# A change to a kernel

A Trainium2 kernel in raw Bass. Each change is traced through the code before it is run; then its result is given, and at the end why.

## The inputs

From the reference program:

~~~python
kernel_name = 'mk_seq_preln_d2_jaxref_r8_0fda52'
~~~

The reference program's inputs, by name, type and shape:

~~~text
L0_attn_x: float32 [2, 1024, 128]
L0_attn_norm_attn_w: float32 [128]
L0_attn_Wq: float32 [128, 128]
L0_attn_Wk: float32 [128, 32]
L0_attn_Wv: float32 [128, 32]
L0_attn_Wo: float32 [128, 128]
L0_attn_qn_w: float32 [8]
L0_attn_kn_w: float32 [8]
L0_attn_ssm_norm_w: float32 [128]
L0_attn_Wx: float32 [128, 320]
L0_attn_Wdt: float32 [64, 128]
L0_attn_bdt: float32 [128]
L0_attn_A_log: float32 [128, 128]
L0_attn_Dp: float32 [128]
L0_attn_Wsel: float32 [128, 128]
L0_attn_bsel: float32 [128]
L0_attn_sel_gate: float32 [128]
L0_attn_Wimp: float32 [128, 128]
L0_attn_bimp: float32 [128]
L0_attn_Wg: float32 [128, 128]
L0_attn_bg: float32 [128]
L0_attn_Wout: float32 [128, 128]
L0_attn_norm_ffn_w: float32 [128]
L0_attn_W1: float32 [128, 1024]
L0_attn_W2: float32 [512, 128]
L0_ffn_scores: float32 [512, 8]
L0_ffn_expert_weights: float32 [512, 2]
L0_ffn_expert_indices: int32 [512, 2]
L0_ffn_w1: float32 [8, 128, 512]
L0_ffn_w2: float32 [8, 512, 128]
L0_ffn_bias: float32 [128]
L1_attn_W_dq: float32 [32, 128]
L1_attn_W_uq: float32 [128, 32]
L1_attn_W_dkv: float32 [32, 128]
L1_attn_W_uk: float32 [128, 32]
L1_attn_W_uv: float32 [128, 32]
L1_attn_W_o: float32 [128, 128]
L1_ffn_w_r1: float32 [128, 32]
L1_ffn_b_r1: float32 [32]
L1_ffn_w_r2: float32 [32, 8]
L1_ffn_b_r2: float32 [8]
L1_ffn_w_h1: float32 [128, 32]
L1_ffn_b_h1: float32 [32]
L1_ffn_w_h2: float32 [32, 1]
L1_ffn_b_h2: float32 [1]
L1_ffn_expert_w1: float32 [8, 256, 64]
L1_ffn_expert_b1: float32 [8, 64]
L1_ffn_expert_w2: float32 [8, 64, 384]
L1_ffn_expert_b2: float32 [8, 384]
L1_ffn_w_s1: float32 [256, 64]
L1_ffn_b_s1: float32 [64]
L1_ffn_w_s2: float32 [64, 384]
L1_ffn_b_s2: float32 [384]
L1_ffn_shared_weight: float32 []
L1_ffn_w_f1: float32 [128, 256]
L1_ffn_b_f1: float32 [256]
L1_ffn_w_f2: float32 [256, 128]
L1_ffn_b_f2: float32 [128]
L1_ffn_integration_weight: float32 [128]
L1_ffn_mu: float32 [128]
~~~

## The kernel

This version passes the check below. Parts that the changes do not touch are left out, as marked.

~~~python
import numpy as np
import concourse.bass as bass
from concourse import mybir
from contextlib import ExitStack, contextmanager
F32 = mybir.dt.float32
BF16 = mybir.dt.bfloat16
I32 = mybir.dt.int32
ALU = mybir.AluOpType
ACT = mybir.ActivationFunctionType
AX = mybir.AxisListType
D = 128
BATCH, SEQ = 2, 1024
T = BATCH * SEQ
BLK = 512
NBLK = T // BLK
TILE = 128
NT = T // TILE
HEADS, KV, HD = 16, 4, 8
GROUPS = 4
N_STATE = 128
R_DT = 64
FF0 = 512
EXPERTS = 8
# ... lines 24 to 48 left out
        self.bank = [pairs[i // 2][:, i % 2, :] for i in range(8)]
# ... lines 50 to 53 left out
        self.hn = self.sb("hn", [128, T])
    def sb(self, name, shape, dt=F32, ctx=None):
        return (ctx or self.ctx).enter_context(self.nc.sbuf_tensor(name, shape, dt))
    def sem(self, name):
        s = self.sem_ctx.enter_context(self.nc.semaphore(name))
        self.sems.append(s)
        return s
# ... lines 61 to 80 left out
    def m(self, name, rows=128, lo=0, n=None):
        o = MOFF[name] + lo
        return self.mats[0:rows, o:o + (MATS[name] - lo if n is None else n)]
    def m_at(self, name, rows, cols=None):
# ... lines 85 to 87 left out
    def c(self, name, rows=128):
        return self.c_at(name, slice(0, rows))
# ... lines 90 to 94 left out
    def link(ins):
        n[0] += 1
        ins.then_inc(sem, 1)
        eng.wait_ge(sem, n[0])
# ... lines 99 to 101 left out
def sl(i, w=BLK):
    return slice(i * w, (i + 1) * w)
def normalise(k, tag, src, ncols, outs, groups=1, eps=1e-5, centre=None):
# ... lines 105 to 107 left out
    with ExitStack() as ctx:
        sq = k.sb(f"{tag}_sq", [128, ncols], ctx=ctx)
# ... lines 110 to 193 left out
def attention(k, tag, q_lin, k_lin, k_heads, v, causal, attn_t, front, units, tok=None, residual=False):
    nc = k.nc
    scale = float(HD) ** -0.5
# ... lines 197 to 200 left out
    KROWS = MROW + 3
# ... lines 202 to 204 left out
    RING = 3
    with ExitStack() as ctx:
# ... lines 207 to 245 left out
        places, done, spent = [], 0, 0
        for place in range(2 * NE):
# ... lines 248 to 252 left out
            done = upto
# ... lines 254 to 275 left out
        normed = k.sem(f"{tag}_normed")
# ... lines 277 to 290 left out
        with nc.Block() as block:
# ... lines 292 to 366 left out
            def _(pe):
                def kj(j):
                    return 0 if shared else j
                def max_unit(i, n):
# ... lines 371 to 375 left out
                    for lo in range(0, w, BLK):
# ... lines 377 to 382 left out
                        ins = nc.tensor.matmul(out[:, lo:hi], lhs, rhs, start=True, stop=not diag)
                        if diag:
                            ins = nc.tensor.matmul(out[:, w - TILE:w], ident_b[:, :], mask_qk[:, :], start=False,
# ... lines 386 to 396 left out
                def exp_unit(i, s):
# ... lines 398 to 402 left out
                    for jj in range(2):
# ... lines 404 to 408 left out
                        ins = nc.tensor.matmul(out[:, c0:BLK], ka[i % RING][0:KROWS, kj(j), sl(kt, TILE)],
                                               qa[i % RING][0:KROWS, j, qb * BLK + c0:(qb + 1) * BLK], start=True,
                                               stop=not diag)
                        if diag:
                            ins = nc.tensor.matmul(out[:, c0:c0 + TILE], ident_b[:, :], mask_kq[:, :],
# ... lines 414 to 492 left out
            def _(act):
# ... lines 494 to 502 left out
                def body(i):
                    for s in range(NE):
# ... lines 505 to 507 left out
                        for jj in range(2):
                            act.wait_ge(exp_scored, 2 * (NE * i + s) + jj + 1)
                            nc.scalar.activation(probs[s % 4][:, jj, c0:BLK], scores_exp[jj][:, c0:BLK], ACT.Exp,
                                                 scale=scale).then_inc(probs_ready, 1)
# ... lines 512 to 544 left out
                def link(ins, value, sem=own_dve):
                    ins.then_inc(sem, 1)
                    dve.wait_ge(sem, value)
# ... lines 548 to 603 left out
def products(k, tag, steps):
# ... lines 605 to 614 left out
    with nc.Block() as block:
        @block.tensor
        def _(pe):
            for n, (_, mms, _) in enumerate(steps):
# ... lines 619 to 621 left out
                for rows, cols, lhs, rhs, first, last in mms:
                    ins = nc.tensor.matmul(k.bank[n % 8][rows, cols], lhs, rhs, start=first, stop=last)
# ... lines 624 to 630 left out
def one(lhs, rhs, rows=slice(0, 128), cols=slice(0, BLK)):
    return [(rows, cols, lhs, rhs, True, True)]
class HybridFront:
# ... lines 634 to 650 left out
        self.y0 = k.sb("norm_guess", [128, BLK], ctx=ctx)
        self.ya = k.sb("norm_step", [128, BLK], ctx=ctx)
# ... lines 653 to 659 left out
        self.fold_made = k.sem("front_fold_made")
        self.fold_copied = k.sem("front_fold_copied")
# ... lines 662 to 691 left out
        self.part_ready = [[k.sem(f"front_part_ready{h}{p}") for p in range(3)] for h in range(2)]
# ... lines 693 to 748 left out
        bank, wc = k.bank, self.wc
        def c(b, n):
            pe.wait_ge(self.x_in[b // 2], 16)
            nc.tensor.matmul(bank[n][:, :], k.m("center"), k.x[:, sl(b)], start=True, stop=True)\
                .then_inc(self.c_made, 1)
# ... lines 754 to 849 left out
    def scalar_first(self, act):
        k, nc = self.k, self.k.nc
        bank = k.bank
        link = linker(act, self.own_act)
# ... lines 854 to 874 left out
        def highs(h):
# ... lines 876 to 880 left out
            nc.scalar.copy(self.kparts[0][rows, :], self.k_main[rows, :]).then_inc(self.part_ready[h][0], 1)
        def middles(h, rest):
            for i, b in enumerate((2 * h, 2 * h + 1)):
                act.wait_ge(rest, i + 1)
                nc.scalar.copy(self.qparts[1][:, sl(b)], self.q_rest[b]).then_inc(self.part_ready[h][1], 1)
            act.wait_ge(rest, 3)
            rows = sl(h, 64)
            nc.scalar.copy(self.kparts[1][rows, :], self.k_rest[rows, :]).then_inc(self.part_ready[h][1], 1)
# ... lines 889 to 891 left out
        act.wait_ge(self.fold_copied, 1)
        nc.scalar.copy(self.wkt[:, :], bank[4][0:32, 320:448]).then_inc(self.kturn_copied, 1)
# ... lines 894 to 902 left out
    def scalar_second(self, act):
# ... lines 904 to 906 left out
        nc.scalar.copy(self.rs_tok[:, :], k.bank[5][:, 0:NT]).then_inc(self.rs_copied, 1)
        self.middles(1, self.rest_second)
    def vector_first(self, dve):
        k, nc = self.k, self.k.nc
        bank = k.bank
        link = linker(dve, self.own_dve)
# ... lines 913 to 939 left out
        def newton(h, n):
            rows = sl(h, 64)
            ya, y0 = self.ya[rows, :], self.y0[rows, :]
            dve.wait_ge(self.y0_ready, h + 1)
            link(nc.vector.scalar_tensor_tensor(ya, bank[n][rows, :], k.c_at("stat_eps", rows), y0, ALU.add, ALU.mult))
            link(nc.vector.scalar_tensor_tensor(ya, ya, -0.5, y0, ALU.mult, ALU.mult))
            nc.vector.scalar_tensor_tensor(self.rall[rows, :], ya, 1.5, y0, ALU.add, ALU.mult)\
                .then_inc(self.rall_ready, 1)
# ... lines 948 to 958 left out
        rows = slice(0, 64)
# ... lines 960 to 964 left out
        dve.wait_ge(self.fold_made, 1)
        nc.vector.tensor_copy(self.wc[:, :], bank[4][:, 0:320]).then_inc(self.fold_copied, 1)
# ... lines 967 to 979 left out
        for b in (0, 1):
            dve.wait_ge(self.unit_ready, b + 1)
            dve.wait_ge(self.part_ready[0][0], b + 1)
# ... lines 983 to 985 left out
        dve.wait_ge(self.part_ready[0][0], 3)
        nc.vector.tensor_tensor(self.k_rest[rows, :], self.k_main[rows, :], self.kparts[0][rows, :], ALU.subtract)\
            .then_inc(self.rest_first, 1)
        for b in (0, 1):
            dve.wait_ge(self.rest_first, b + 1)
            dve.wait_ge(self.part_ready[0][1], b + 1)
            nc.vector.tensor_tensor(self.qparts[2][:, sl(b)], self.q_rest[b], self.qparts[1][:, sl(b)], ALU.subtract)\
                .then_inc(self.part_ready[0][2], 1)
        dve.wait_ge(self.rest_first, 3)
        dve.wait_ge(self.part_ready[0][1], 3)
        nc.vector.tensor_tensor(self.kparts[2][rows, :], self.k_rest[rows, :], self.kparts[1][rows, :], ALU.subtract)\
            .then_inc(self.part_ready[0][2], 1)
# ... lines 998 to 1037 left out
def prepare_scan(k, d, ctx, hc, rall, bt, ct, b_turned, x_turned, xparts, sel, onehot, a_neg):
# ... lines 1039 to 1062 left out
    hn_ready = k.sem("prep_hn")
# ... lines 1064 to 1066 left out
    rest_ready = k.sem("prep_rest")
# ... lines 1068 to 1075 left out
    NB = NBLK
    order = [(what, b) for what in ("dr", "z", "sel") for b in range(NB)]
# ... lines 1078 to 1088 left out
    with nc.Block() as block:
        @block.tensor
        def _(pe):
            def product(what, b):
# ... lines 1093 to 1097 left out
                if what == "dr":
                    pe.wait_ge(xn_ready, NB if b == 0 else b + 1)
                    ins = nc.tensor.matmul(out[0:R_DT, :], k.m("Wx", lo=0, n=R_DT), x, start=True, stop=True)
                elif what == "z":
                    pe.wait_ge(dr_ready, b + 1)
                    pe.wait_ge(ones_set, 1)
                    ins = nc.tensor.matmul(out[:, :], k.m("Wdt", R_DT + 1), dr[:, sl(b)], start=True, stop=True)
                elif what == "sel":
                    ins = nc.tensor.matmul(out[:, :], k.m("Wsel"), x, start=True, stop=True)
                elif what == "B":
                    ins = nc.tensor.matmul(out[:, :], k.m("Wx", lo=R_DT, n=N_STATE), x, start=True, stop=True)
                elif what == "C":
                    ins = nc.tensor.matmul(out[:, :], k.m("Wx", lo=R_DT + N_STATE, n=N_STATE), x, start=True, stop=True)
                elif what == "imp":
                    pe.wait_ge(xg_ready, b + 1)
                    ins = nc.tensor.matmul(out[:, :], k.m("Wimp"), xg[:, sl(b)], start=True, stop=True)
                elif what == "g":
                    ins = nc.tensor.matmul(out[:, :], k.m("Wg"), xg[:, sl(b)], start=True, stop=True)
                elif what == "r1":
                    rows = sl(b, 32)
                    ins = nc.tensor.matmul(out[:, :], k.m_at("spread_1", rows).to_broadcast([32, 128]), rall[rows, :],
                                           start=True, stop=True)
                else:
# ... lines 1121 to 1125 left out
                    for j in range(4):
                        ins = nc.tensor.transpose(out[:, sl(j, TILE)], src[:, sl(4 * b + j, TILE)], k.m("ident"))
                ins.then_inc(made, 1)
# ... lines 1129 to 1135 left out
        def _(act):
# ... lines 1137 to 1141 left out
            nc.scalar.activation(a_neg, a_neg, ACT.Exp).then_inc(a_made, 1)
            for b in range(NB):
                out = ready("dr", b)
                nc.scalar.copy(dr[0:R_DT, sl(b)], out[0:R_DT, :]).then_inc(dr_ready, 1)
            for b in range(NB):
# ... lines 1147 to 1149 left out
                nc.scalar.activation(log1[:, sl(b)], log1[:, sl(b)], ACT.Ln, bias=1.0).then_inc(logs_ready, 1)
# ... lines 1151 to 1155 left out
            for b in range(NB):
                out = ready("imp", b)
                nc.scalar.activation(imp[:, sl(b)], out[:, :], ACT.Sigmoid, bias=k.c("bimp")).then_inc(imp_ready, 1)
                out = ready("g", b)
                nc.scalar.activation(gate[:, sl(b)], out[:, :], ACT.Sigmoid, bias=k.c("bg")).then_inc(gate_ready, 1)
            for b in range(NB):
                act.wait_ge(dtx_ready, b + 1)
                nc.scalar.copy(parts[0][:, sl(b)], gate[:, sl(b)]).then_inc(high_ready, 1)
# ... lines 1164 to 1169 left out
            nc.scalar.copy(b_turned[:, sl(NB - 1, 4), :].rearrange("p t m -> p (t m)"), out[:, :]).then_inc(b_copied, 1)
            for b in range(NB):
                act.wait_ge(rest_ready, b + 1)
                nc.scalar.copy(parts[1][:, sl(b)], log1[:, sl(b)]).then_inc(middle_ready, 1)
                out = ready("xturn", b)
                nc.scalar.copy(x_turned[:, sl(b, 4), :].rearrange("p t m -> p (t m)"), out[:, :]).then_inc(x_copied, 1)
        @block.vector
        def _(dve):
# ... lines 1178 to 1204 left out
            def rest(b):
                dve.wait_ge(high_ready, b + 1)
                dve.wait_ge(dtx_ready, b + 1)
                nc.vector.tensor_tensor(log1[:, sl(b)], gate[:, sl(b)], parts[0][:, sl(b)], ALU.subtract)\
                    .then_inc(rest_ready, 1)
            def low(b):
                dve.wait_ge(middle_ready, b + 1)
                dve.wait_ge(rest_ready, b + 1)
                nc.vector.tensor_tensor(parts[2][:, sl(b)], log1[:, sl(b)], parts[1][:, sl(b)], ALU.subtract)\
                    .then_inc(low_ready, 1)
            gated(0)
            gated(1)
            for b in range(NB):
                out = ready("r1", b)
                nc.vector.tensor_tensor(k.hn[:, sl(b)], hc[:, sl(b)], out[:, :], ALU.mult).then_inc(hn_ready, 1)
# ... lines 1220 to 1259 left out
def scan_states(k, ctx, bt, ct, a_neg, dt_rows, xparts, b_turned, x_turned, sel, onehot, ssm_in):
# ... lines 1261 to 1305 left out
    with nc.Block() as block:
# ... lines 1307 to 1320 left out
        def _(pe):
            def fill(b, jj, n):
# ... lines 1323 to 1326 left out
                if n in TURNED:
                    t = turned_index(b, jj, n)
                    buf = ut[TURNED.index(n) % 2]
                    for i in range(8):
                        pe.wait_ge(ut_ready, 8 * t + i + 1)
                        ins = nc.tensor.transpose(pair[:, i // 4, sl(i % 4, TILE)], buf[:, i, :], k.m("ident"))
                        if i == 7:
                            ins.then_inc(ut_turned, 1)
                    return
                if n == POOLED:
                    pe.wait_ge(pool_made, s + 1)
                    for i in range(8):
                        ins = nc.tensor.transpose(pair[:, i // 4, sl(i % 4, TILE)], ut_pool[:, i, :], k.m("ident"))
                    ins.then_inc(pool_turned, 1)
# ... lines 1341 to 1401 left out
        def _(act):
            nc.scalar.activation(k.warm[:, :], k.m("ident")[0:1, 0:1], ACT.Exp)
            def columns(b, jj):
# ... lines 1405 to 1409 left out
                nc.scalar.copy(a_now[:, :, :], src).then_inc(now_copied, 1)
                src = x_turned[:, 8 * b:8 * b + 8, :].rearrange("p t (g j) -> p t g j", g=4)
                nc.scalar.copy(x_now[:, :, :, :], src[:, :, :, bass.ds(4 * jj, 4)]).then_inc(now_copied, 1)
                act.wait_ge(now_copied, 2 * s + 2)
            def decay(b, jj, n):
# ... lines 1415 to 1419 left out
                nc.scalar.activation(da[n % 4][:, :], dt[n % 4][:, :], ACT.Exp, scale=a_now[:, g, jp:jp + 1])\
                    .then_inc(decay_ready, 1)
            def make_input(b, jj, n):
# ... lines 1423 to 1425 left out
                for i in range(8):
                    nc.scalar.activation(ut[TURNED.index(n) % 2][:, i, :], b_turned[:, 8 * b + i, :], ACT.Copy,
                                         scale=x_now[:, i, g, jp:jp + 1]).then_inc(ut_ready, 1)
# ... lines 1429 to 1439 left out
        def _(dve):
# ... lines 1441 to 1460 left out
            def take_sums(b):
                dve.wait_ge(y_done, b + 1)
                for h in range(2):
                    cols = slice(b * SEQ + h * BLK, b * SEQ + (h + 1) * BLK)
                    last = nc.vector.scalar_tensor_tensor(ssm_in[:, cols], k.hn[:, cols], k.c("Dp"), y_bank[h][:, :],
# ... lines 1466 to 1477 left out
        def _(pool):
# ... lines 1479 to 1495 left out
            for b in range(2):
                for n in range(UNITS):
                    unit(b, 0, n)
                with pool.Fori(1, STEPS) as jj:
                    for n in range(UNITS):
# ... lines 1501 to 1506 stand in the diff
        self.attn_t, self.ssm_in = attn_t, ssm_in
        nt = MOE_T // TILE
        self.w1 = k.sb("moe_w1", [128, EXPERTS, FF0], ctx=ctx)
        self.w2 = k.sb("moe_w2", [128, EXPERTS, self.CHUNKS, 128], ctx=ctx)
# ... lines 1511 to 1517 left out
        self.rows = k.sb("moe_rows", [3 * EXPERTS, MOE_T], BF16, ctx)
        self.picked = k.sb("moe_picked", [3 * EXPERTS, EXPERTS], ctx=ctx)
        self.pick = k.sb("moe_pick", [3 * EXPERTS, EXPERTS], BF16, ctx)
        self.fold = k.sb("lat_fold", [128, 256], ctx=ctx)
# ... lines 1522 to 1526 left out
        self.merged = k.sem("mid_merged")
        self.x1_ready = k.sem("mid_x1")
        self.squared = k.sem("mid_squared")
# ... lines 1530 to 1536 stand in the diff
        self.glu_ready = k.sem("mid_glu")
        self.down_made = k.sem("mid_down")
        self.added = k.sem("mid_added")
        self.fold_made = k.sem("mid_fold_made")
        self.fold_copied = k.sem("mid_fold_copied")
        self.wp_ready = k.sem("mid_wp")
        self.rows_made = k.sem("mid_rows_made")
        self.rows_ready = k.sem("mid_rows")
        self.c_made = k.sem("mid_c_made")
        self.csq_ready = k.sem("mid_csq")
        self.c_copied = k.sem("mid_c_copied")
        self.group_made = k.sem("mid_group_made")
        self.group_guessed = k.sem("mid_group_guessed")
        self.group_ready = k.sem("mid_group_ready")
        self.spread_made = k.sem("mid_spread")
        self.hs_ready = k.sem("mid_hs")
        self.hn_ready = k.sem("mid_hn")
# ... lines 1554 to 1556 left out
        self.weighted = k.sem("mid_weighted")
# ... lines 1558 to 1560 left out
        self.evac_ready = k.sem("mid_evac")
        self.rest_ready = k.sem("mid_rest")
        self.rest_pool = k.sem("mid_rest_pool")
        self.v_copied = k.sem("mid_v_copied")
        self.own_dve = k.sem("mid_own_dve")
        self.own_act = k.sem("mid_own_act")
        self.part_ready = [[k.sem(f"mid_part{h}{p}") for p in range(3)] for h in range(2)]
        self.sent = [[k.sem(f"mid_sent{h}{p}") for p in range(3)] for h in range(2)]
# ... lines 1569 to 1575 stand in the diff
        self.rest = p[4:8]
        self.c_kept, self.hs = s[0:3], s[3]
        self.gy0, self.gya, self.norms = (self.attn_t[:, sl(b)] for b in (0, 2, 3))
        self.evac = [self.w1[:, i, :] for i in range(4)]
# ... lines 1580 to 1584 left out
    def part(self, which, p, b):
        return self.halves[b // 2][which][p][:, sl(b % 2)]
    def send(self, sp, h, p):
        sp.wait_ge(self.part_ready[h][p], 4)
        for which, lin in enumerate((self.d["q_lin"], self.d["k_lin"])):
            sp.dma_start(lin[p][:, sl(h, SEQ)], self.halves[h][which][p]).then_inc(self.sent[h][p], 16)
# ... lines 1591 to 1599 left out
            load_part(0, p)
    def sync_second(self, sp):
        for p in range(3):
            self.send(sp, 0, p)
# ... lines 1604 to 1632 stand in the diff
    def centre(self, pe, n, b):
        nc, k = self.k.nc, self.k
        nc.tensor.matmul(k.bank[n][:, :], k.m("center"), k.x[:, sl(b)], start=True, stop=True).then_inc(self.c_made, 1)
    def group_stats(self, n, members):
        nc, k = self.k.nc, self.k
        for i, slot in enumerate(members):
            last = nc.tensor.matmul(k.bank[n][sl(i, 32), :], k.m("mean128").to_broadcast([128, 32]), self.csq[slot],
                                    start=True, stop=True, skip_group_check=True)
        last.then_inc(self.group_made, 1)
    def group_spread(self, pe, i, n):
        nc, k = self.k.nc, self.k
        rows = sl(i, 32)
        nc.tensor.matmul(k.bank[n][:, :], k.m_at("spread_f", rows).to_broadcast([32, 128]), self.norms[rows, :],
                         start=True, stop=True).then_inc(self.spread_made, 1)
    def project(self, pe, b, nq, nk, nv):
        nc, k = self.k.nc, self.k
        x = k.hn[:, sl(b)]
        nc.tensor.matmul(k.bank[nq][:, :], self.fold[:, 0:128], x, start=True, stop=True).then_inc(self.proj_made, 1)
        nc.tensor.matmul(k.bank[nk][:, :], self.wkv[:, 0:128], x, start=True, stop=True).then_inc(self.proj_made, 1)
        for j in range(4):
            last = nc.tensor.matmul(k.bank[nv][:, sl(j, TILE)], k.hn[:, sl(4 * b + j, TILE)], self.wkv[:, 128:256],
                                    start=True, stop=True)
        last.then_inc(self.proj_made, 1)
    def tensor_first(self, pe):
        k, nc = self.k, self.k.nc
        bank, order, NC = k.bank, self.GLU_ORDER, self.CHUNKS
# ... lines 1659 to 1662 left out
        def stat(b):
            pe.wait_ge(self.squared, b + 1)
            nc.tensor.matmul(bank[4 + b][:, :], k.m("mean128").to_broadcast([128, 128]), self.sq[b % 2], start=True,
# ... lines 1666 to 1671 left out
        merge(3)
        stat(2)
        stat(3)
# ... lines 1675 to 1681 stand in the diff
                pe.wait_ge(self.glu_ready, n - 1)
            xf = self.attn_t[:, sl(b)]
            nc.tensor.matmul(bank[n % 2][:, :], k.m("W1", lo=c * 128, n=128), xf, start=True, stop=True)
            nc.tensor.matmul(bank[2 + n % 2][:, :], k.m("W1", lo=FF0 + c * 128, n=128), xf, start=True, stop=True)\
                .then_inc(self.up_made, 1)
        def lower(n):
            i, c = n // NC, n % NC
# ... lines 1689 to 1696 stand in the diff
            if n == 5:
                pe.wait_ge(self.xf_ready, 4)
                nc.tensor.matmul(bank[7][:, 0:128], k.m("W_dq", 32), k.m("W_uqT", 32), start=True, stop=True)
# ... lines 1700 to 1706 stand in the diff
                    last = nc.tensor.matmul(bank[6][0:3 * EXPERTS, sl(j, TILE)],
# ... lines 1708 to 1717 stand in the diff
                nc.tensor.matmul(bank[6][:, 0:128], k.m("W_dkv", 32), self.keff[:, :], start=True, stop=True)
                nc.tensor.matmul(bank[6][:, 128:256], k.m("W_dkv", 32), self.veff[:, :], start=True, stop=True)\
                    .then_inc(self.fold_made, 1)
            if n == 10:
                pe.wait_ge(self.fold_copied, 4)
                pe.wait_ge(self.added, 1)
                self.centre(pe, 6, 0)
            if n == 11:
                pe.wait_ge(self.added, 2)
                self.centre(pe, 7, 2)
            if n == 13:
                pe.wait_ge(self.added, 3)
                pe.wait_ge(self.c_copied, 1)
                self.centre(pe, 6, 3)
            if n == 14:
                pe.wait_ge(self.csq_ready, 3)
                pe.wait_ge(self.c_copied, 2)
                self.group_stats(7, (0, 1, 2))
        for n in range(4 * NC):
# ... lines 1737 to 1740 left out
        lower(4 * NC - 1)
        pe.wait_ge(self.group_ready, 1)
        pe.wait_ge(self.c_copied, 3)
        self.group_spread(pe, 0, 6)
        self.group_spread(pe, 1, 7)
        pe.wait_ge(self.added, 3)
        self.group_spread(pe, 2, 4)
        def weights(e):
            if e >= 2:
                pe.wait_ge(self.weighted, 4 * (e - 1))
            elif e == 1:
                pe.wait_ge(self.added, 4)
            else:
                pe.wait_ge(self.hn_ready, 2)
            nc.tensor.matmul(bank[4 + e % 2][:, :], self.pick[:, e:e + 1].to_broadcast([3 * EXPERTS, 128]),
                             self.rows[:, :], start=True, stop=True).then_inc(self.wbc_made, 1)
        def moe_up(n):
            e, c = n // NC, n % NC
# ... lines 1759 to 1762 left out
        def moe_lower(n):
            e, c = n // NC, n % NC
            pe.wait_ge(self.weighted, n + 1)
            nc.tensor.matmul(bank[3][:, :], self.w2[:, e, c, :], self.hid[n % 4], start=n == 0,
                             stop=n == EXPERTS * NC - 1).then_inc(self.moe_down, 1)
        N = EXPERTS * NC
        pe.wait_ge(self.glu_ready, 4 * NC)
        pe.wait_ge(self.hs_ready, 1)
        pe.wait_ge(self.moe_in, 32)
        for n in range(N):
# ... lines 1773 to 1775 left out
            if n % NC == 2 and n + 2 < N:
                weights(n // NC + 1)
            if n >= 2:
                moe_lower(n - 2)
            if n == 2:
                pe.wait_ge(self.hn_ready, 1)
                self.project(pe, 2, 2, 6, 7)
            if n == 7:
                pe.wait_ge(self.hn_ready, 2)
                pe.wait_ge(self.rest_ready, 2)
                pe.wait_ge(self.v_copied, 1)
                self.project(pe, 3, 2, 6, 7)
            if n == 12:
                pe.wait_ge(self.rest_ready, 4)
# ... lines 1790 to 1816 stand in the diff
            pe.wait_ge(self.v_copied, 4)
    def scalar_first(self, act):
        k, nc = self.k, self.k.nc
        bank, order, NC = k.bank, self.GLU_ORDER, self.CHUNKS
        link = linker(act, self.own_act)
        def square(b):
            act.wait_ge(self.x1_ready, b + 1)
            if b >= 2:
                act.wait_ge(self.stat_made, b - 1)
# ... lines 1826 to 1835 stand in the diff
                act.wait_ge(self.xf_ready, NBLK)
            nc.scalar.activation(self.csq[slot], bank[n][:, :], ACT.Square).then_inc(self.csq_ready, 1)
        def group_guess(i, n, rows):
            act.wait_ge(self.group_made, i + 1)
            link(nc.scalar.activation(self.gy0[rows, :], bank[n][rows, :], ACT.Ln, bias=k.c_at("eps_ln", rows)))
            nc.scalar.activation(self.gy0[rows, :], self.gy0[rows, :], ACT.Exp, scale=-0.5)\
                .then_inc(self.group_guessed, 1)
# ... lines 1843 to 1852 left out
        self.group_guess = group_guess
        nc.scalar.preload_act_table_set("natural_log_exp_and_others")
# ... lines 1855 to 1862 left out
        for n in range(4 * NC):
            silu(n)
            if n == 10:
                centred_square(0, 6, 0)
            if n == 11:
                centred_square(1, 7, 1)
            if n == 13:
                centred_square(2, 6, 2)
            if n == 14:
                nc.scalar.preload_act_table_set("natural_log_exp_and_others")
# ... lines 1873 to 1893 stand in the diff
        nc.scalar.copy(self.part(which, 0, b), k.bank[n][:, :]).then_inc(self.part_ready[b // 2][0], 1)
    def copy_v(self, act, i, b, n):
        nc, k = self.k.nc, self.k
        act.wait_ge(self.proj_made, 3 * i + 3)
        nc.scalar.copy(self.v[:, 4 * b:4 * b + 4, :, :].rearrange("p t h d -> p (t h d)"), k.bank[n][:, :])\
# ... lines 1899 to 1920 stand in the diff
        k, nc = self.k, self.k.nc
        bank, order, NC = k.bank, self.GLU_ORDER, self.CHUNKS
        link = linker(dve, self.own_dve)
        self.link = link
        def x1(b):
            dve.wait_ge(self.merged, b + 1)
# ... lines 1927 to 1933 stand in the diff
            link(nc.vector.scalar_tensor_tensor(ya, ya, 1.5, y0, ALU.add, ALU.mult))
            nc.vector.scalar_tensor_tensor(self.attn_t[:, sl(b)], k.hn[:, sl(b)], k.c("norm_ffn_w"), ya, ALU.mult,
                                           ALU.mult).then_inc(self.xf_ready, 1)
        def token_weights():
            nt = MOE_T // TILE
            shape = [128, nt, EXPERTS]
            iota = k.m("iota8").unsqueeze(1).to_broadcast(shape)
            dve.wait_ge(self.small_in, 32)
            link(nc.vector.tensor_copy(self.idx[:, :, :], self.idx_i[:, :, :]))
            for c in range(2):
                link(nc.vector.tensor_tensor(self.tmp[:, :, c, :], self.idx[:, :, c:c + 1].to_broadcast(shape), iota,
                                             ALU.is_equal))
                link(nc.vector.tensor_tensor(self.tmp[:, :, c, :], self.tmp[:, :, c, :],
                                             self.wgt[:, :, c:c + 1].to_broadcast(shape), ALU.mult))
            link(nc.vector.tensor_tensor(self.wt[:, :, :], self.tmp[:, :, 0, :], self.tmp[:, :, 1, :], ALU.add))
            wp, rest = self.wp, self.wrest
            link(nc.vector.tensor_copy(wp[:, :, 0, :], self.wt[:, :, :]))
            link(nc.vector.tensor_tensor(rest[:, :, :], self.wt[:, :, :], wp[:, :, 0, :], ALU.subtract))
            link(nc.vector.tensor_copy(wp[:, :, 1, :], rest[:, :, :]))
            link(nc.vector.tensor_tensor(wp[:, :, 2, :], rest[:, :, :], wp[:, :, 1, :], ALU.subtract))
            eye = k.m("ident", 3 * EXPERTS, n=3 * EXPERTS).rearrange("r (p e) -> r e p", p=3)
            link(nc.vector.tensor_reduce(self.picked[:, :], eye, AX.X, ALU.add))
            nc.vector.tensor_copy(self.pick[:, :], self.picked[:, :]).then_inc(self.wp_ready, 1)
# ... lines 1957 to 1960 left out
            nc.vector.tensor_tensor(self.glu[n % 2], self.silu[n % 2], bank[2 + n % 2][:, :], ALU.mult)\
                .then_inc(self.glu_ready, 1)
        def add(i):
# ... lines 1964 to 1970 stand in the diff
        def group_newton(i, n, rows):
            y0, ya = self.gy0[rows, :], self.gya[rows, :]
            dve.wait_ge(self.group_guessed, i + 1)
            link(nc.vector.scalar_tensor_tensor(ya, bank[n][rows, :], k.c_at("eps_ln", rows), y0, ALU.add, ALU.mult))
            link(nc.vector.scalar_tensor_tensor(ya, ya, -0.5, y0, ALU.mult, ALU.mult))
            nc.vector.scalar_tensor_tensor(self.norms[rows, :], ya, 1.5, y0, ALU.add, ALU.mult)\
# ... lines 1977 to 1983 stand in the diff
        x1(1)
# ... lines 1985 to 2008 stand in the diff
            if n == 10:
                keep(0, 6, 0)
            if n == 11:
# ... lines 2012 to 2014 left out
            if n == 14:
                group_newton(0, 7, slice(0, 96))
        normed(0, 6, self.hs, 0, self.hs_ready)
        normed(1, 7, k.hn[:, sl(2)], 1, self.hn_ready)
        normed(2, 4, k.hn[:, sl(3)], 2, self.hn_ready)
        add(3)
        for n in range(EXPERTS * NC):
            e = n // NC
            dve.wait_ge(self.gelu_ready, n + 1)
# ... lines 2024 to 2044 stand in the diff
        keep(4, 4, 1)
# ... lines 2046 to 2055 stand in the diff
        front = MiddleFront(k, d, ctx, attn_t, ssm_in, v)
        attention(k, "attn1", by_head(d["q_lin"]), by_head(d["k_lin"]), HEADS, v, True, attn_t, front,
                  [(0, 1), (1, 1), (0, 0), (1, 0), (2, 1), (3, 1), (2, 0), (3, 0)], ssm_in, residual=True)
    k.free_stale()
def experts_of_layer1(k, d, y):
    nc = k.nc
    xi = k.hn
# ... lines 2063 to 2097 left out
def split_bias(k, ctx, b2, b2w, arrived):
# ... lines 2099 to 2102 left out
    rest = k.sb("eb2_rest", shape, F32, ctx)
    acc = k.sb("eb2_acc", shape, F32, ctx)
    own = k.sem("eb2_own")
    with nc.Block() as block:
        @block.vector
        def _(dve):
# ... lines 2109 to 2111 left out
            link(nc.vector.tensor_tensor(rest[:, :], b2[:, :], hi[:, :], ALU.subtract))
            link(nc.vector.tensor_copy(mid[:, :], rest[:, :]))
            link(nc.vector.tensor_tensor(rest[:, :], rest[:, :], mid[:, :], ALU.subtract))
# ... lines 2115 to 2117 left out
            nc.vector.scalar_tensor_tensor(b2w[:, :], rest[:, :], k.c("part2", PICK_ROWS), acc[:, :], ALU.mult, ALU.add)
def route(k, ctx, masks, mixw, picks, shared_w):
# ... lines 2120 to 2132 left out
    steps = [("act", one(k.m("w_r1"), k.hn[:, sl(b)], rows=slice(0, 32)),
              lambda p, b=b: nc.scalar.activation(g1[:, sl(b)], p[0:32, :], ACT.Gelu, bias=k.c("b_r1", 32)))
             for b in blocks(T)]
    products(k, "route_p1", steps)
    b_r2 = k.m("b_r2").unsqueeze(1).to_broadcast([128, NT, EXPERTS])
    products(k, "route_p2", [
        ("dve", [(slice(0, 128), sl(t, EXPERTS), g1[:, sl(t, TILE)], k.m("w_r2", 32), True, True) for t in range(NT)],
# ... lines 2140 to 2143 left out
    with nc.Block() as block:
        @block.vector
        def _(dve):
# ... lines 2147 to 2159 left out
            nc.vector.tensor_tensor(best[:, :, 1], best[:, :, 1], best[:, :, 0], ALU.subtract).then_inc(diff, 1)
            for c in range(2):
                for copy in range(3):
                    nc.vector.tensor_tensor(tok[:, :, c, sl(copy, EXPERTS)], idx[:, :, c:c + 1].to_broadcast(shape),
# ... lines 2164 to 2175 left out
            part = 3 * EXPERTS
# ... lines 2177 to 2181 left out
        def _(act):
            nc.scalar.activation(shared_w[:, :], k.c("shared_weight"), ACT.Sigmoid).then_inc(exps, 1)
            act.wait_ge(diff, 1)
            nc.scalar.activation(best[:, :, 1], best[:, :, 1], ACT.Exp).then_inc(exps, 1)
            nc.scalar.copy(ident_b[:, :], k.m("ident"))
    per = BLK // TILE
    steps = []
# ... lines 2189 to 2198 left out
    steps = []
# ... lines 2200 to 2214 left out
def refine(k, ctx, xi, masks, mixw, picks, shared_w, w2, b2w, half_b, hb2, arrived, y):
# ... lines 2216 to 2275 left out
    with nc.Block() as block:
        @block.tensor
        def _(pe):
            def hidden(u):
                if second(u):
                    pe.wait_ge(xi_ready, u - NBLK + 1)
                    pe.wait_ge(v_ready, u - NBLK + 1)
                for p in range(PAIRS + 1):
# ... lines 2284 to 2291 left out
                    ins = nc.tensor.matmul(out, lx, xi[:, cols(u)], start=True, stop=not second(u))
                    if second(u):
                        ins = nc.tensor.matmul(out, lv, v[:, cols(u)], start=False, stop=True)
                    ins.then_inc(hid_scored, 1)
# ... lines 2296 to 2365 left out
        def _(act):
# ... lines 2367 to 2380 left out
            def gates(u, s):
# ... lines 2382 to 2384 left out
                if s == SHARED:
                    nc.scalar.activation(gate[u % 2][:, s, :], bank_of(u, 2, s)[:, :], ACT.Tanh, bias=half_b[:, 2:3],
                                         scale=0.5).then_inc(gate_ready, 1)
# ... lines 2388 to 2390 left out
            def alphas(u, s):
# ... lines 2392 to 2394 left out
                if s == SHARED:
                    nc.scalar.activation(alpha[:, s, :], bank_of(u, 0, s)[:, :], ACT.Tanh, bias=half_b[:, 0:1],
                                         scale=0.5).then_inc(alpha_ready, 1)
# ... lines 2398 to 2400 left out
            def log_exp(u):
                act.wait_ge(clipped, u + 1)
                nc.scalar.preload_act_table_set("natural_log_exp_and_others")
                nc.scalar.activation(beta[u % 2][:, :, :], beta[u % 2][:, :, :], ACT.Exp).then_inc(exped, 1)
                act.wait_ge(exped, u + 1)
                nc.scalar.activation(beta[u % 2][:, :, :], beta[u % 2][:, :, :], ACT.Ln, bias=1.0).then_inc(logged, 1)
# ... lines 2407 to 2445 left out
        def _(dve):
# ... lines 2447 to 2473 left out
            def step_ahead(u):
# ... lines 2475 to 2496 left out
                dve.wait_ge(alpha_ready, 3 * (u - NBLK) + 3)
# ... lines 2498 to 2535 left out
        def _(sp):
# ... lines 2537 to 2539 left out
            sp.wait_ge(y_sent, 16 * NBLK)
# ... lines 2541 to 2544 left out
        for name, rows in (("q", HEADS), ("k", HEADS)):
# ... lines 2546 to 2677 left out
~~~

## The check

Each version is built for the chip and then run in the instruction-level simulator with its race detector on. The run must end, and the outputs must be finite and agree with the reference within bounds. A version can fail by a data race, a semaphore race, a deadlock, NaN or inf, wrong values, a read of memory that it has not written, or a refusal by the build. The simulator fills memory that was never written with NaN and refuses most reads of bytes that still belong to an earlier tile.

## Change 1, to the kernel above

~~~diff
--- before.py
+++ after.py
@@ -1501,6 +1501,8 @@
                         unit(b, jj, n)
 class MiddleFront:
     GLU_ORDER = [0, 2, 3, 1]
+    LATENT = [2, 3, 1]
+    SPLIT = [4, 9, 27]
     CHUNKS = FF0 // 128
     def __init__(self, k, d, ctx, attn_t, ssm_in, v):
         self.k, self.d, self.v = k, d, v
@@ -1530,7 +1532,6 @@
         self.stat_made = k.sem("mid_stat")
         self.guessed = k.sem("mid_guessed")
         self.xf_ready = k.sem("mid_xf")
-        self.based = k.sem("mid_base")
         self.base_ready = k.sem("mid_base_ready")
         self.up_made = k.sem("mid_up")
         self.silu_ready = k.sem("mid_silu")
@@ -1569,7 +1570,7 @@
     def borrow(self, probs, qa, ka, ident_b, const_ready):
         p = [probs[i][:, j, :] for i in range(4) for j in range(2)]
         s = [self.ssm_in[:, sl(i)] for i in range(4)]
-        self.sq, self.y0, self.ya = p[0:2], p[2:4], p[4:6]
+        self.sq, self.y0, self.ya = p[0:2], s, p[4:6]
         self.silu, self.glu = p[0:2], p[2:4]
         self.hid = p[0:4]
         self.csq = p[4:7]
@@ -1604,29 +1605,21 @@
     def gpsimd_first(self, pool):
         k, nc = self.k, self.k.nc
         self.k.clear_stale(pool)
-        done = 0
         for b in blocks(T):
-            if b:
-                nc.gpsimd.tensor_scalar_add(k.x[:, sl(b)], k.x[:, sl(b)], k.c("moe_bias")).then_inc(self.based, 1)
-                pool.wait_ge(self.based, b)
             pool.wait_ge(self.x1_ready, b + 1)
             nc.gpsimd.tensor_tensor(k.x[:, sl(b)], k.x[:, sl(b)], k.hn[:, sl(b)], ALU.add).then_inc(self.base_ready, 1)
     def gpsimd_second(self, pool):
         nc = self.k.nc
-        steps = [(b, which) for b in (1, 0) for which in range(2)]
-        for n, (b, which) in enumerate(steps):
-            pool.wait_ge(self.evac_ready, n + 1)
-            pool.wait_ge(self.part_ready[0][0], n + 1)
-            nc.gpsimd.tensor_tensor(self.evac[n], self.evac[n], self.part(which, 0, b), ALU.subtract)\
+        for which in range(2):
+            pool.wait_ge(self.evac_ready, which + 1)
+            pool.wait_ge(self.part_ready[0][0], which + 3)
+            nc.gpsimd.tensor_tensor(self.evac[which], self.evac[which], self.part(which, 0, 0), ALU.subtract)\
                 .then_inc(self.rest_pool, 1)
-            if n:
-                self.low(pool, n - 1, *steps[n - 1])
-        self.low(pool, 3, *steps[3])
-    def low(self, pool, n, b, which):
-        pool.wait_ge(self.rest_pool, n + 1)
-        pool.wait_ge(self.part_ready[0][1], n + 1)
-        self.k.nc.gpsimd.tensor_tensor(self.part(which, 2, b), self.evac[n], self.part(which, 1, b), ALU.subtract)\
-            .then_inc(self.part_ready[0][2], 1)
+        pool.wait_ge(self.rest_pool, 2)
+        for which in range(2):
+            pool.wait_ge(self.part_ready[0][1], which + 3)
+            nc.gpsimd.tensor_tensor(self.part(which, 2, 0), self.evac[which], self.part(which, 1, 0), ALU.subtract)\
+                .then_inc(self.part_ready[0][2], 1)
     def before_ring(self, pool, slot):
         for p in range(3):
             pool.wait_ge(self.sent[2 - slot][p], 32)
@@ -1675,7 +1668,7 @@
         def up(n):
             b, c = order[n // NC], n % NC
             if c == 0:
-                pe.wait_ge(self.xf_ready, b + 1)
+                pe.wait_ge(self.xf_ready, n // NC + 1)
             if n == 0:
                 pe.wait_ge(self.x1_ready, NBLK)
             if n >= 2:
@@ -1689,8 +1682,8 @@
             pe.wait_ge(self.glu_ready, n + 1)
             if c == 0 and i >= 2:
                 pe.wait_ge(self.added, i - 1)
-            if c == 0 and i < 2:
-                pe.wait_ge(self.xf_ready, 2)
+            if c == 0 and i == 1:
+                pe.wait_ge(self.xf_ready, NBLK)
             nc.tensor.matmul(bank[4 + i % 2][:, :], k.m("W2", lo=c * 128, n=128), self.glu[n % 2], start=c == 0,
                              stop=c == NC - 1).then_inc(self.down_made, 1)
         def beside(n):
@@ -1700,7 +1693,10 @@
                 nc.tensor.matmul(bank[7][:, 128:256], k.m("W_uqT", 32), k.m("W_dq", 32), start=True, stop=True)
                 nc.tensor.matmul(bank[7][0:32, 256:384], k.m("W_uv"), k.m("W_oT"), start=True, stop=True)\
                     .then_inc(self.fold_made, 1)
-            if n == 6:
+            if n == 7:
+                pe.wait_ge(self.fold_copied, 2)
+                nc.tensor.matmul(bank[7][0:32, 384:512], k.m("W_uk"), self.fold[:, 128:256], start=True, stop=True)\
+                    .then_inc(self.fold_made, 1)
                 pe.wait_ge(self.wp_ready, 1)
                 pe.wait_ge(self.const_ready, 1)
                 for j in range(4):
@@ -1708,10 +1704,6 @@
                                             self.wp[:, j, :, :].rearrange("p a e -> p (a e)"), self.ident_b[:, :],
                                             start=True, stop=True)
                 last.then_inc(self.rows_made, 1)
-            if n == 7:
-                pe.wait_ge(self.fold_copied, 2)
-                nc.tensor.matmul(bank[7][0:32, 384:512], k.m("W_uk"), self.fold[:, 128:256], start=True, stop=True)\
-                    .then_inc(self.fold_made, 1)
             if n == 8:
                 pe.wait_ge(self.fold_copied, 3)
                 pe.wait_ge(self.rows_ready, 1)
@@ -1790,27 +1782,32 @@
                 pe.wait_ge(self.v_copied, 2)
                 pe.wait_ge(self.added, 4)
                 self.centre(pe, 2, 1)
+            if n == 16:
+                pe.wait_ge(self.csq_ready, 4)
+                self.group_stats(6, (0,))
+            if n == 22:
+                pe.wait_ge(self.group_ready, 2)
+                self.group_spread(pe, 0, 7)
+            if n == 25:
+                pe.wait_ge(self.hn_ready, 3)
+                pe.wait_ge(self.c_copied, 4)
+                self.project(pe, 1, 2, 6, 7)
         for n in (N - 2, N - 1):
             moe_lower(n)
         pe.wait_ge(self.x3_ready, 1)
-        pe.wait_ge(self.c_copied, 4)
         self.centre(pe, 4, 0)
+        pe.wait_ge(self.rest_ready, 6)
+        pe.wait_ge(self.v_copied, 3)
     def tensor_second(self, pe, n):
-        if n == 6:
+        if n == 5:
             pe.wait_ge(self.csq_ready, 5)
-            pe.wait_ge(self.weighted, EXPERTS * self.CHUNKS)
-            self.group_stats(5, (0, 1))
-        if n == 11:
-            pe.wait_ge(self.group_ready, 2)
+            self.group_stats(5, (2,))
+        if n == 13:
+            pe.wait_ge(self.group_ready, 3)
+            self.group_spread(pe, 0, 6)
+        if n == 19:
+            pe.wait_ge(self.hn_ready, 4)
             pe.wait_ge(self.c_copied, 5)
-            self.group_spread(pe, 0, 6)
-            self.group_spread(pe, 1, 4)
-        if n == 14:
-            pe.wait_ge(self.hn_ready, 4)
-            self.project(pe, 1, 5, 6, 4)
-        if n == 18:
-            pe.wait_ge(self.part_ready[0][0], 2)
-            pe.wait_ge(self.v_copied, 3)
             self.project(pe, 0, 5, 6, 4)
         if n == 23:
             pe.wait_ge(self.part_ready[0][0], 4)
@@ -1826,10 +1823,8 @@
             nc.scalar.activation(self.sq[b % 2], k.hn[:, sl(b)], ACT.Square).then_inc(self.squared, 1)
         def guess(b):
             act.wait_ge(self.stat_made, b + 1)
-            if b >= 2:
-                act.wait_ge(self.xf_ready, b - 1)
-            link(nc.scalar.activation(self.y0[b % 2], bank[4 + b][:, :], ACT.Ln, bias=k.c("eps_rms")))
-            nc.scalar.activation(self.y0[b % 2], self.y0[b % 2], ACT.Exp, scale=-0.5).then_inc(self.guessed, 1)
+            link(nc.scalar.activation(self.y0[b], bank[4 + b][:, :], ACT.Ln, bias=k.c("eps_rms")))
+            nc.scalar.activation(self.y0[b], self.y0[b], ACT.Exp, scale=-0.5).then_inc(self.guessed, 1)
         def centred_square(i, n, slot):
             act.wait_ge(self.c_made, i + 1)
             if i == 0:
@@ -1873,21 +1868,28 @@
                 group_guess(0, 7, slice(0, 96))
         for n in range(EXPERTS * NC):
             gelu(n)
-            if n in (4, 9):
-                i = 0 if n == 4 else 1
-                self.high(act, i, 2 + i, 0, 2)
-                self.high(act, i, 2 + i, 1, 6)
-                self.copy_v(act, i, 2 + i, 7)
-            if n in (7, 12):
-                i = 0 if n == 7 else 1
+            if n in self.SPLIT:
+                i = self.SPLIT.index(n)
+                b = self.LATENT[i]
+                self.high(act, i, b, 0, 2)
+                self.high(act, i, b, 1, 6)
+                self.copy_v(act, i, b, 7)
+            if n - 3 in self.SPLIT:
+                i = self.SPLIT.index(n - 3)
+                b = self.LATENT[i]
                 for which in range(2):
                     act.wait_ge(self.rest_ready, 2 * i + which + 1)
-                    nc.scalar.copy(self.part(which, 1, 2 + i), self.rest[2 * i + which]).then_inc(self.part_ready[1][1], 1)
+                    nc.scalar.copy(self.part(which, 1, b), self.rest[(2 * i + which) % 4])\
+                        .then_inc(self.part_ready[b // 2][1], 1)
+            if n == 18:
+                nc.scalar.preload_act_table_set("natural_log_exp_and_others")
+                group_guess(1, 6, slice(0, 32))
             if n == 14:
                 act.wait_ge(self.part_ready[1][2], 4)
                 centred_square(3, 2, 0)
         nc.scalar.preload_act_table_set("natural_log_exp_and_others")
-        centred_square(4, 4, 1)
+        act.wait_ge(self.part_ready[1][2], 4)
+        centred_square(4, 4, 2)
     def high(self, act, i, b, which, n):
         nc, k = self.k.nc, self.k
         act.wait_ge(self.proj_made, 3 * i + which + 1)
@@ -1899,22 +1901,19 @@
             .then_inc(self.v_copied, 1)
     def scalar_second(self, act):
         nc, k = self.k.nc, self.k
-        self.group_guess(1, 5, slice(0, 64))
+        self.group_guess(2, 5, slice(0, 32))
     def scalar_third(self, act):
-        self.split(act, 2, 1)
         self.split(act, 3, 0)
     def split(self, act, i, b):
         nc, k = self.k.nc, self.k
         for which in range(2):
-            n = 2 * (i - 2) + which
             act.wait_ge(self.proj_made, 3 * i + which + 1)
-            nc.scalar.copy(self.evac[n], k.bank[5 + which][:, :]).then_inc(self.evac_ready, 1)
+            nc.scalar.copy(self.evac[which], k.bank[5 + which][:, :]).then_inc(self.evac_ready, 1)
             self.high(act, i, b, which, 5 + which)
         self.copy_v(act, i, b, 4)
         for which in range(2):
-            n = 2 * (i - 2) + which
-            act.wait_ge(self.rest_pool, n + 1)
-            nc.scalar.copy(self.part(which, 1, b), self.evac[n]).then_inc(self.part_ready[0][1], 1)
+            act.wait_ge(self.rest_pool, which + 1)
+            nc.scalar.copy(self.part(which, 1, b), self.evac[which]).then_inc(self.part_ready[0][1], 1)
     def v_wait(self, act, b):
         act.wait_ge(self.v_copied, 2 if b else 4)
     def vector_first(self, dve):
@@ -1927,7 +1926,10 @@
             nc.vector.scalar_tensor_tensor(k.hn[:, sl(b)], bank[b][:, :], 0.5, k.hn[:, sl(b)], ALU.mult, ALU.add)\
                 .then_inc(self.x1_ready, 1)
         def newton(b):
-            y0, ya = self.y0[b % 2], self.ya[b % 2]
+            i = order.index(b)
+            y0, ya = self.y0[b], self.ya[i % 2]
+            if i >= 2:
+                dve.wait_ge(self.xf_ready, i - 1)
             dve.wait_ge(self.guessed, b + 1)
             link(nc.vector.scalar_tensor_tensor(ya, bank[4 + b][:, :], k.c("eps_rms"), y0, ALU.add, ALU.mult))
             link(nc.vector.scalar_tensor_tensor(ya, ya, -0.5, y0, ALU.mult, ALU.mult))
@@ -1964,7 +1966,12 @@
             b = order[i]
             dve.wait_ge(self.down_made, NC * (i + 1))
             dve.wait_ge(self.base_ready, NBLK if i else 1)
-            nc.vector.tensor_tensor(k.x[:, sl(b)], k.x[:, sl(b)], bank[4 + i % 2][:, :], ALU.add).then_inc(self.added, 1)
+            if b:
+                ins = nc.vector.scalar_tensor_tensor(k.x[:, sl(b)], k.x[:, sl(b)], k.c("moe_bias"), bank[4 + i % 2][:, :],
+                                                     ALU.add, ALU.add)
+            else:
+                ins = nc.vector.tensor_tensor(k.x[:, sl(b)], k.x[:, sl(b)], bank[4 + i % 2][:, :], ALU.add)
+            ins.then_inc(self.added, 1)
         def keep(i, n, slot):
             dve.wait_ge(self.csq_ready, i + 1)
             nc.vector.tensor_copy(self.c_kept[slot], bank[n][:, :]).then_inc(self.c_copied, 1)
@@ -1977,7 +1984,7 @@
                 .then_inc(self.group_ready, 1)
         def normed(i, n, out, slot, sem):
             dve.wait_ge(self.spread_made, i + 1)
-            dve.wait_ge(self.c_copied, 3 if i < 3 else 5)
+            dve.wait_ge(self.c_copied, max(i + 1, 3))
             nc.vector.tensor_tensor(out, self.c_kept[slot], bank[n][:, :], ALU.mult).then_inc(sem, 1)
         self.keep, self.group_newton, self.normed = keep, group_newton, normed
         x1(0)
@@ -1985,24 +1992,23 @@
         x1(2)
         newton(0)
         x1(3)
-        newton(1)
-        newton(2)
-        newton(3)
-        token_weights()
         for n in range(4 * NC):
             gated(n)
+            if n in (0, 1, 3):
+                newton(order[(0, 1, 3).index(n) + 1])
+            if n == 4:
+                token_weights()
             if n >= NC and n % NC == 0:
                 add(n // NC - 1)
             if n == 5:
                 dve.wait_ge(self.fold_made, 1)
                 nc.vector.tensor_copy(self.fold[:, :], bank[7][:, 0:256]).then_inc(self.fold_copied, 1)
                 nc.vector.tensor_copy(self.veff[:, :], bank[7][0:32, 256:384]).then_inc(self.fold_copied, 1)
-            if n == 6:
-                dve.wait_ge(self.rows_made, 1)
-                nc.vector.tensor_copy(self.rows[:, :], bank[6][0:3 * EXPERTS, :]).then_inc(self.rows_ready, 1)
             if n == 7:
                 dve.wait_ge(self.fold_made, 2)
                 nc.vector.tensor_copy(self.keff[:, :], bank[7][0:32, 384:512]).then_inc(self.fold_copied, 1)
+                dve.wait_ge(self.rows_made, 1)
+                nc.vector.tensor_copy(self.rows[:, :], bank[6][0:3 * EXPERTS, :]).then_inc(self.rows_ready, 1)
             if n == 8:
                 dve.wait_ge(self.fold_made, 3)
                 nc.vector.tensor_copy(self.wkv[:, :], bank[6][:, 0:256]).then_inc(self.fold_copied, 1)
@@ -2024,21 +2030,27 @@
             dve.wait_ge(self.wbc_made, e + 1)
             nc.vector.tensor_tensor(self.hid[n % 4], self.hid[n % 4], bank[4 + e % 2][:, :], ALU.mult)\
                 .then_inc(self.weighted, 1)
-            if n in (4, 9):
-                i = 0 if n == 4 else 1
+            if n in self.SPLIT:
+                i = self.SPLIT.index(n)
+                b = self.LATENT[i]
                 for which in range(2):
-                    dve.wait_ge(self.part_ready[1][0], 2 * i + which + 1)
-                    nc.vector.tensor_tensor(self.rest[2 * i + which], bank[2 + 4 * which][:, :], self.part(which, 0, 2 + i),
-                                            ALU.subtract).then_inc(self.rest_ready, 1)
-            if n in (7, 12):
-                i = 0 if n == 7 else 1
+                    dve.wait_ge(self.part_ready[b // 2][0], 2 * (i % 2) + which + 1)
+                    nc.vector.tensor_tensor(self.rest[(2 * i + which) % 4], bank[2 + 4 * which][:, :],
+                                            self.part(which, 0, b), ALU.subtract).then_inc(self.rest_ready, 1)
+            if n - 3 in self.SPLIT:
+                i = self.SPLIT.index(n - 3)
+                b = self.LATENT[i]
                 for which in range(2):
-                    dve.wait_ge(self.part_ready[1][1], 2 * i + which + 1)
+                    dve.wait_ge(self.part_ready[b // 2][1], 2 * (i % 2) + which + 1)
                     dve.wait_ge(self.rest_ready, 2 * i + which + 1)
-                    nc.vector.tensor_tensor(self.part(which, 2, 2 + i), self.rest[2 * i + which], self.part(which, 1, 2 + i),
-                                            ALU.subtract).then_inc(self.part_ready[1][2], 1)
+                    nc.vector.tensor_tensor(self.part(which, 2, b), self.rest[(2 * i + which) % 4],
+                                            self.part(which, 1, b), ALU.subtract).then_inc(self.part_ready[b // 2][2], 1)
             if n == 14:
                 keep(3, 2, 0)
+            if n == 19:
+                group_newton(1, 6, slice(0, 32))
+            if n == 23:
+                normed(3, 7, k.hn[:, sl(1)], 0, self.hn_ready)
         dve.wait_ge(self.moe_down, EXPERTS * NC)
         nc.vector.scalar_tensor_tensor(k.x[:, sl(0)], bank[3][:, :], k.c("moe_bias"), k.x[:, sl(0)], ALU.add, ALU.add)\
             .then_inc(self.x3_ready, 1)
@@ -2046,10 +2058,9 @@
     def vector_second(self, dve, n):
         k = self.k
         if n == 6:
-            self.group_newton(1, 5, slice(0, 64))
-        if n == 11:
-            self.normed(3, 6, k.hn[:, sl(1)], 0, self.hn_ready)
-            self.normed(4, 4, k.hn[:, sl(0)], 1, self.hn_ready)
+            self.group_newton(2, 5, slice(0, 32))
+        if n == 14:
+            self.normed(4, 6, k.hn[:, sl(0)], 1, self.hn_ready)
 def latent_layer(k, d, attn_t, ssm_in):
     with ExitStack() as ctx:
         v = k.sb("v1", [128, NT, HEADS, HD], ctx=ctx)
~~~

### Trace

1. Inventory, in diff order.
- Class: `LATENT = [2, 3, 1]` and `SPLIT = [4, 9, 27]` are added, and semaphore `based` goes.
- `borrow`: `y0` moves from p[2:4] to the four `ssm_in` blocks s.
- GpSimd: the bias pre-add goes, and the second part handles block 0 only, with evac[0..1].
- PE first part: `up` waits xf_ready n//NC+1; `lower` waits xf_ready 4 at i=1 only; the rows matmuls (bank 6) move from n=6 to n=7; block 1's stats (bank 6), spread (bank 7) and projection (2, 6, 7) enter the MoE loop at n=16, 22, 25.
- PE second part: only block 0 remains, at n=5, 13, 19.
- ScalarE: `guess` loses its xf_ready wait; SPLIT drives high/v/middle; a guess is added at n=18; `centred_square(4, 4, 2)`.
- VectorE: `newton` follows `order`; `add` takes the bias; newtons and `token_weights` move into the GLU loop; `normed` waits max(i+1, 3).

2. y0 in ssm_in. Could `guess(b)` overwrite ssm_in before merge b reads it? `guess` waits stat_made b+1; `stat(b)` waits squared b+1; `square(b)` waits x1_ready b+1; `x1` waits merged b+1. Block b is past its merge. The body of `merge` is left out. Later, s[0] becomes c_kept[0]: `keep(0)` waits csq_ready 1, and `centred_square` with i=0 waits xf_ready 4, so every newton has read its y0. s[3]=`hs` is written later still.

3. ya and csq share p[4:6]. Newton i uses ya[i%2], and i=2 waits xf_ready 1, i=3 waits 2. Order 0,2,3,1 gives xf_ready 1,2,3,4, and `up` at n=0,4,8,12 waits 1,2,3,4. These match.

4. Stat banks now live longer: banks 4..7 hold stats until the newtons read them. `lower(0)` writes bank 4 after up(0) waited xf_ready 1 (newton(0) done). Bank 5 is read by newton(1), the last one; `if c == 0 and i == 1: pe.wait_ge(self.xf_ready, NBLK)` covers it. Bank 7 at n=5 waits xf_ready 4, and bank 6 comes at n=7. Can this hang? newton(1) follows gated(3) on VectorE, needing only up(3), while lower(4) is issued later. It closes.

5. Rows at n=7. PE waits fold_copied 2 (VectorE n=5), writes bank 7, then waits wp_ready (VectorE n=4), then writes bank 6. VectorE at n=7 waits fold_made 2, then rows_made 1. PE n=8 waits fold_copied 3 and rows_ready 1 before reusing bank 6. No cycle appears.

6. Bias. `base` is now x + hn; `add` for b≠0 computes (x+moe_bias)+bank, with a single PSUM tensor input, which is legal. Block 0 gets the bias at x3 as before. `add(i≥1)` waits base_ready 4. The removed `based` waits ordered only the removed pre-add against its own second instruction.

7. Block 1 in the MoE loop, by counts.
- n=12: centre(2,1) gives c_made 4. ScalarE n=14 waits part_ready[1][2] 4 (VectorE n=12), writes csq[0]=p[4], csq_ready 4; VectorE keeps it, c_copied 4.
- n=16: stats into bank 6 rows 0..31, whose earlier readers finished by rest_ready 4, waited at n=12. group_made 2.
- ScalarE n=18 writes gy0[0:32]. Had VectorE finished with the old gy0? PE waited group_ready 1 before making group 2, so yes.
- VectorE n=19 writes norms[0:32]; the earlier spread read them, and `normed(0)` waited spread_made 1. group_ready 2.
- n=22: spread into bank 7 (v_copied 2 waited at n=12), spread_made 4. VectorE n=23: normed(3) waits spread 4 and c_copied 4, hn_ready 3.
- n=25: project waits hn_ready 3 and c_copied 4. Bank 2 is free by c_copied 4 (keep waits for the square), bank 6 by group_ready 2, bank 7 by hn_ready 3.
Lookahead: at n=22 PE's moe_lower(20) already needs VectorE at 20, past n=19; at n=25 lower(23) needs weighted 24, with spread 4 already issued. No hang.

8. ScalarE's table set is switched at n=18, in the middle of the gelus. Would gelu(19) run on the wrong set? The Trainium skill states that the back end places a load before every activation needing one. The code before this loop already goes from a natural-log preload to gelu without a printed gelu preload.

9. Third split, n=27 and 30. i=2, b=1: high waits proj_made 7, 8; rest waits part_ready[0][0] 1, 2; rest slots are (4,5)%4 = 0,1, that is p[4], p[5]. csq[0]=p[4] was read by PE at n=16, before proj_made, hence before these writes. Middles at n=30 wait rest_ready 5, 6; lows wait part_ready[0][1] 1, 2. `part_ready[0][2]` gets two from VectorE and two from GpSimd, and its only printed wait is for 4.
Is halves[0] free at n=27? Its definition is left out; `before_ring` waits sent[2-slot], which fits ring slot 2, with nothing printed using it earlier.

10. Tail. PE `centre(4,0)` follows x3_ready, so bank 4's weight reads are over. csq[2]=p[6]=rest[2], whose last use closes by part_ready[1][2] 4; block 1 uses only p[4], p[5]. The removed weighted-32 wait is replaced by moe_lower(31)'s own. PE ends with rest_ready 6 and v_copied 3, freeing banks 2, 6, 7 for attention.

11. Second part. PE n=5 stats bank 5 (group_made 3), VectorE n=6 newton waits group_guessed 3, PE n=13 waits group_ready 3, spread_made 5 into bank 6. VectorE n=14 normed(4) gives hn_ready 4. PE n=19 waits hn_ready 4 and c_copied 5, covering banks 5, 6, 4. Projection 3 yields proj_made 10..12, which `split(act, 3, 0)` expects.
Does p[6]=probs[3] get overwritten by attention before n=5? The unprinted scheduling decides; the earlier version read probs[2] at n=6, and place n=19 precedes v_copied 4, so the places appear to precede the exponentials.

12. GpSimd second part: evac_ready 1, 2; part_ready[0][0] 3, 4; rest_pool 1, 2; part_ready[0][1] 3, 4. ScalarE's middles wait rest_pool 1, 2 and do not depend on GpSimd's lows. `v_wait` 2 for half 1 and 4 for half 0 fits order 2,3,1,0.

13. Weighing: no printed line fails. The riskiest new access is y0 in ssm_in, closed by stat_made → squared → x1_ready → merged and by `centred_square`'s xf_ready 4. Residual doubt lies in the unprinted halves[0] and attention places. The forecast is a pass.

Verdict before the run: it passes the check (chance of passing: 82 in 100).

### Result

The version passed the check. It also gave the right result on a Trainium2 chip.

## Why change 1 passed

A near version failed with a data race:

~~~text
RaceCondition: Single-core race (core 0)
WRITE(attn1_probs2) without proper synchronization with prior op READ(attn1_probs2) which is DVE instruction #811, but this WRITE is only synchronized with DVE instructions through #810.
[cut]
~~~

From that version to this one:

~~~diff
--- before.py
+++ after.py
@@ -1927,5 +1927,8 @@
                 .then_inc(self.x1_ready, 1)
         def newton(b):
-            y0, ya = self.y0[b], self.ya[b % 2]
+            i = order.index(b)
+            y0, ya = self.y0[b], self.ya[i % 2]
+            if i >= 2:
+                dve.wait_ge(self.xf_ready, i - 1)
             dve.wait_ge(self.guessed, b + 1)
             link(nc.vector.scalar_tensor_tensor(ya, bank[4 + b][:, :], k.c("eps_rms"), y0, ALU.add, ALU.mult))
~~~

The easiest place to break is reuse of the two `ya` scratch blocks, both in `probs[2]` (`p[4:6]`). The last instruction of `newton` reads `ya` and signals only `xf_ready`; `link` waits cover just the earlier ones. Before the change, `guess` waited `xf_ready` b-1 for b >= 2, and `newton` waited `guessed`, so reuse was ordered through ScalarE. The change drops that wait, since `y0` now has four blocks, and runs the blocks in order 0, 2, 3, 1.

The passing version alternates slots by position, `self.ya[i % 2]`, and adds `dve.wait_ge(self.xf_ready, i - 1)`: newton(3) waits 1 before reusing newton(0)'s slot, newton(1) waits 2 before reusing newton(2)'s.

The near version used `self.ya[b % 2]` with no wait. Its message has a write of `attn1_probs2` synchronised only through DVE #810 against a read by #811. That fits the link before, and the final read. The pair is likely newton(3)'s last read and newton(1)'s first write, both in slot 1; newton(0) and newton(2) share slot 0, but `up(0)` waits `xf_ready` 1, so gated(0) probably orders them (its waits are left out).

The deciding rule is the message's: queue order on VectorE does not order the pair. The Trainium skill's measured same-engine hazard is read-after-write; this write-after-read on a chip is not run.

The trace in hindsight. Step 3 decided it: it matched slots to the `xf_ready` waits 1 and 2, exactly the lines the near version lacks. Step 13 then named the `y0` move as riskiest, while the near run shows `ya` reuse to be a real hazard; step 3 did not note that the dropped `guess` wait had guarded it before. Steps 2, 9 and 11 leaned on left-out lines: the body of `merge`, the `halves` definition, and the attention places, where step 11 guessed that they precede the exponentials. The pass settles those three doubts for this version in the simulator, and the chip gave the right result.

To carry over. When a change reorders steps that share scratch slots, or drops a wait on another engine, list each slot's last reader, the semaphore that it or a later compute instruction of its engine signals, and a wait on that semaphore before the slot's next write, even on the same engine (where an explicit drain serves too).
